# A change to a kernel

A Trainium2 kernel in raw Bass. Each change is traced through the code before it is run; then its result is given, and at the end why.

## The inputs

From the reference program:

~~~python
kernel_name = 'mk_prb_d2_jaxref_r8_03ef42'
~~~

The reference program's inputs, by name, type and shape:

~~~text
L0_attn_x: float32 [4, 1024, 128]
L0_attn_Wq: float32 [128, 128]
L0_attn_Wk: float32 [128, 128]
L0_attn_Wv: float32 [128, 128]
L0_attn_Wo: float32 [128, 128]
L0_attn_bo: float32 [128]
L0_ffn_gate_w: float32 [128, 8]
L0_ffn_gate_b: float32 [8]
L0_ffn_expert_w: float32 [8, 128, 128]
L0_ffn_expert_b: float32 [8, 128]
L1_attn_W_q: float32 [128, 128]
L1_attn_W_k: float32 [128, 128]
L1_attn_W_v: float32 [128, 128]
L1_attn_W_o: float32 [128, 128]
L1_attn_gn_weight: float32 [128]
L1_attn_gn_bias: float32 [128]
L1_ffn_n1_w: float32 [128]
L1_ffn_n2_w: float32 [128]
L1_ffn_wq: float32 [128, 128]
L1_ffn_wk: float32 [128, 128]
L1_ffn_wv: float32 [128, 128]
L1_ffn_wo: float32 [128, 128]
L1_ffn_qn_w: float32 [8]
L1_ffn_kn_w: float32 [8]
L1_ffn_gate_w: float32 [4, 128]
L1_ffn_e0_up: float32 [256, 128]
L1_ffn_e0_down: float32 [128, 256]
L1_ffn_e1_w1: float32 [256, 128]
L1_ffn_e1_w2: float32 [256, 128]
L1_ffn_e1_down: float32 [128, 256]
L1_ffn_e2_l1: float32 [256, 128]
L1_ffn_e2_l2: float32 [256, 256]
L1_ffn_e2_l3: float32 [256, 256]
L1_ffn_e2_l4: float32 [128, 256]
L1_ffn_e3_down: float32 [128, 128]
L1_ffn_e3_up: float32 [256, 128]
L1_ffn_e3_out: float32 [128, 256]
~~~

## The kernel

This version passes the check below. Parts that the changes do not touch are left out, as marked.

~~~python
from contextlib import ExitStack
import numpy as np
import concourse.bass as bass
from concourse import mybir
F32 = mybir.dt.float32
BF16 = mybir.dt.bfloat16
U8 = mybir.dt.uint8
ALU = mybir.AluOpType
ACT = mybir.ActivationFunctionType
AX_X = mybir.AxisListType.X
P = 128
D = 128
# ... lines 13 to 152 left out
class Done:
# ... lines 154 to 160 left out
    def before(self, who, ch):
        return 1 + len(self.events[who]) * ch
def stage_first(nc, c):
# ... lines 164 to 176 left out
    done = Done(nc, "p1_", {
        "pe_a": ["T"], "act_a": ["XT"], "dve_a": ["VAR", "XN"], "pool_a": ["RSTD"],
        "pe_b": ["LG", "Q", "K", "V", "M0", "M1", "WT", "WB", "M2", "M3"],
        "act_b": ["EXP", "QH", "KH", "V", "WT"],
        "dve_b": ["LGT", "LG", "QR", "KR", "WTS", "BASE"],
        "pool_b": ["BASE", "QL", "KL"]})
    at, before = done.at, done.before
# ... lines 184 to 189 left out
    with ph, nc.Block() as block:
        @block.vector
        def _(dve):
# ... lines 193 to 205 left out
            def norm(i, s):
                ch, t0 = 2 * i + s, TB * i + TC * s
                dve.wait_ge(done["pool_a"], at("pool_a", ch, "RSTD"))
                dve.wait_ge(done["pe_a"], before("pe_a", ch))
# ... lines 210 to 216 left out
            def behind(i, s, nxt):
# ... lines 218 to 224 left out
                dve.wait_ge(done["pe_b"], at("pe_b", ch, "LG"))
                gb = tab(c, "gate_b").unsqueeze(1).to_broadcast([P, TC, E0])
                dve.tensor_tensor(lg[:, :, :], c.ps[:, bV, 0:TC * E0].rearrange("p (t e) -> p t e", e=E0), gb,
                                  ALU.add).then_inc(done["dve_b"], 1)
                dve.wait_ge(done["dve_b"], at("dve_b", ch, "LGT"))
                link(dve.tensor_reduce(mx[:, 0, :], lg[:, :, :], AX_X, ALU.max))
                dve.tensor_tensor(lg[:, :, :], lg[:, :, :], bc(0), ALU.subtract).then_inc(done["dve_b"], 1)
                if nxt:
                    statistics(*nxt)
                for n, (a, bank) in enumerate((("QH", bQ), ("KH", bK))):
                    dve.wait_ge(done["act_b"], at("act_b", ch, a))
                    dve.wait_ge(done["pool_b"], before("pool_b", ch))
                    dve.tensor_tensor(rest[:, n, :], c.ps[:, bank, :], parts[:, s, n, 0, :],
                                      ALU.subtract).then_inc(done["dve_b"], 1)
# ... lines 239 to 247 left out
                dve.tensor_tensor(wts[:, :, :], lg[:, :, :], bc(2), ALU.mult).then_inc(done["dve_b"], 1)
                if nxt:
                    norm(*nxt)
                dve.wait_ge(done["pe_b"], at("pe_b", ch, "WB"))
                dve.wait_ge(done["pool_b"], at("pool_b", ch, "BASE"))
                dve.tensor_tensor(mix[:, :, :], c.ps[:, bV, :].rearrange("p (t d) -> p t d", d=D),
                                  c.acc_all[:, bass.ds(t0, TC), :], ALU.add).then_inc(done["dve_b"], 1)
                dve.wait_ge(done["dve_b"], at("dve_b", ch, "BASE"))
                assert links[0] == LINKS
                for j in range(TC):
                    dve.wait_ge(done["pe_b"], at("pe_b", ch, f"M{j}"))
# ... lines 259 to 277 left out
        def _(pool):
# ... lines 279 to 286 left out
            def behind(i, s, nxt):
# ... lines 288 to 293 left out
                for n, src in enumerate(("QR", "KR")):
                    pool.wait_ge(done["dve_b"], at("dve_b", ch, src))
# ... lines 296 to 303 left out
        def _(act):
# ... lines 305 to 307 left out
            def behind(i, s, nxt):
                ch = 2 * i + s
                act.wait_ge(done["dve_b"], at("dve_b", ch, "LG"))
                act.activation(ge[:, :, :], lg[:, :, :], ACT.Exp).then_inc(done["act_b"], 1)
                for n, (k, bank) in enumerate((("Q", bQ), ("K", bK))):
                    act.wait_ge(done["pe_b"], at("pe_b", ch, k))
                    act.wait_ge(stored[s], 16 + 32 * i)
                    act.activation(parts[:, s, n, 0, :], c.ps[:, bank, :], ACT.Copy).then_inc(done["act_b"], 1)
                act.wait_ge(done["pe_b"], at("pe_b", ch, "V"))
# ... lines 317 to 319 left out
                act.wait_ge(done["pe_b"], at("pe_b", ch, "WT"))
# ... lines 321 to 344 left out
        def _(pe):
            tile = lambda j: slice(j * P, (j + 1) * P)
            def turn(i, s):
                ch = 2 * i + s
                pe.wait_ge(done["dve_a"], at("dve_a", ch, "XN"))
                pe.wait_ge(done["act_a"], before("act_a", ch))
# ... lines 351 to 353 left out
            def behind(i, s, nxt):
                ch = 2 * i + s
                b = done["pe_b"]
# ... lines 357 to 367 left out
                pe.wait_ge(done["dve_b"], before("dve_b", ch))
                pe.wait_ge(done["act_b"], before("act_b", ch))
# ... lines 370 to 373 left out
                pe.wait_ge(done["dve_b"], at("dve_b", ch, "LGT"))
# ... lines 375 to 377 left out
                pe.wait_ge(done["dve_b"], at("dve_b", ch, "WTS"))
# ... lines 379 to 394 left out
def stage_attention(nc, c, name, layer, v_all, out_all):
# ... lines 396 to 417 left out
    with ph, nc.Block() as block:
# ... lines 419 to 484 left out
        def _(act):
# ... lines 486 to 494 left out
            def group(n, before):
                for k in range(NE):
                    for hh in range(G):
                        step(n, k, hh)
                        if (k, hh) == (1, 1) and before:
# ... lines 500 to 573 left out
                ins.then_inc(s_filled, 1)
            def scores(n, i, s, k, hh):
                j, q0, w = EXP_STEPS[k]
                if k == 0 and hh == 0:
                    pe.wait_ge(e_rows[s], 16 * 4 * (i + 1))
                pair, a = hh // 2, hh % 2
                rows = slice(ROWS * a, ROWS * (a + 1))
                at = T * pair
                pe.wait_ge(x_taken, 4 * NE * n + 4 * k + hh + 1)
                pe.matmul(c.ps[:, XB + a, 0:w], ke[rows, s, at + P * j:at + P * (j + 1)], qe[rows, s, at + q0:at + q0 + w],
                          start=True, stop=True).then_inc(x_filled, 1)
            def values(n, s, k):
                j, q0, w = EXP_STEPS[k]
                if k == 0:
                    pe.wait_ge(v_staged, n + 1)
                if k in DIAG:
                    pe.wait_ge(masked, len(DIAG) * n + DIAG.index(k) + 1)
                else:
                    pe.wait_ge(x_taken, 2 + 4 * NE * n + 4 * (k + 1))
                half = q0 // CH
                for hh in range(G):
                    ins = pe.matmul(c.ps[32 * hh:32 * hh + 32, OB + half, q0 - CH * half:q0 - CH * half + w],
                                    c.vst[:, s, G * j + hh, :], prob[:, k % 4, hh, 0:w],
                                    start=(j == 0), stop=(j == 4 * half + 3))
                ins.then_inc(pv_done, 1)
            def group(n, i, s, first=False, follow=2):
                todo = ring_uses(n, i, s, first, follow)
                for k in range(NE):
                    mine = [u for u in todo if u[-1] == k]
                    for u in mine[:1]:
                        ring_use(*u)
                    scores(n, i, s, k, 0)
                    scores(n, i, s, k, 1)
                    if k >= 2:
                        if k == 2 and not first:
                            pe.wait_ge(o_read, n)
                        values(n, s, k - 2)
                    elif not first:
                        values(n - 1, 1 - s, NE - 2 + k)
                    scores(n, i, s, k, 2)
                    for u in mine[1:2]:
                        ring_use(*u)
                    scores(n, i, s, k, 3)
                    for u in mine[2:]:
                        ring_use(*u)
            for u in first_uses():
                ring_use(*u)
            group(0, 0, 0, first=True)
            group(1, 0, 1)
            with pe.Fori(1, N // 2 - 1) as i:
                for s in range(2):
                    group(2 * i + s, i, s)
            group(N - 2, N // 2 - 1, 0, follow=1)
            group(N - 1, N // 2 - 1, 1, follow=0)
            for k in (NE - 2, NE - 1):
                values(N - 1, 1, k)
            ring_use(*last_turn())
    c.norms += N
def by_group(ap4, t, n):
    return ap4[:, :, t:t + n, :].rearrange("p g t d -> p t g d")
def stage_between(nc, c):
    ph = ExitStack()
    sb = lambda name, shape, dt=F32: ph.enter_context(nc.sbuf_tensor("p3_" + name, shape, dt))
    sem = lambda name: nc.alloc_semaphore("p3_" + name)
    aos, aoT = sb("aos", [P, TC, D]), sb("aoT", [P, CH])
    stats, mv = sb("stats", [P, TC, 6]), sb("mv", [P, TC, 2])
    var_eps, rstd = sb("var_eps", [P, TC]), sb("rstd", [P, TC])
    ms, r1 = sb("ms", [P, TC]), sb("r1", [P, 2, TC])
    xn, xnT, hT = sb("xn", [P, TC, D]), sb("xnT", [P, 2, CH]), sb("hT", [P, 2, CH])
    rqk = sb("rqk", [P, 2, 2, CH])
    qhead = sb("qhead", [P, 2 * G, CH])
    ktok, vtok = sb("ktok", [P, TC, D]), sb("vtok", [P, TC, D])
    vhead = c.vst[:, :, :, :].rearrange("p s n r -> p (s n r)").rearrange("p (u r) -> p u r", u=TC * NG)
    sc = sb("sc", [P, 4, G * P])
    qk, sq = sb("qk", [P, TC, 2 * D]), sb("sq", [P, TC, 2 * D])
    hs, hr = sb("hs", [P, TC * 2 * H]), sb("hr", [P, TC * 2 * H])
    state, step = sb("state", [P, 2, TC, D]), sb("step", [P, TC, D])
    parts = sb("parts", [P, 2, 3, CH], BF16)
    rest = sb("rest", [P, 2, CH])
    chain_a, chain_b, hs_chain, pool_chain, cleared = (sem(n) for n in ("chain_a", "chain_b", "hs_chain", "pool_chain", "cleared"))
# ... lines 654 to 660 stand in the diff
    at, before = done.at, done.before
    scored, masked, valued = sem("scored"), sem("masked"), sem("valued")
    stored = [sem("stored0"), sem("stored1")]
    NR = TC * NG
    with ph, nc.Block() as block:
        @block.gpsimd
        def _(pool):
            for who in done.events:
                pool.sem_inc(done[who], 1)
            pool.sem_inc(scored, 1)
            pool.sem_inc(masked, 2)
            pool.sem_inc(valued, 4)
            for ahead in stored:
                pool.sem_inc(ahead, 16)
            pool.memset(vhead[:, :, :], 0.0).then_inc(cleared, 1)
            def low_parts(ch, n, src):
                pool.wait_ge(done["dve_b"], at("dve_b", ch, src))
                fixed(pool)
                pool.tensor_copy(parts[:, n, 1, :], rest[:, n, :]).then_inc(pool_chain, 1)
                pool.wait_ge(pool_chain, 2 * ch + n + 1)
                pool.tensor_tensor(parts[:, n, 2, :], rest[:, n, :], parts[:, n, 1, :], ALU.subtract).then_inc(done["pool_b"], 1)
            def gather(i, s):
                ch = 2 * i + s
                pool.wait_ge(done["pe_a"], before("pe_a", ch))
                fixed(pool)
                pool.tensor_copy(aos[:, :, :].rearrange("p t (g d) -> p t g d", g=NG),
                                 by_group(c.ao_all[:, bass.ds(NG * i, NG), :, :], TC * s, TC)).then_inc(done["pool_a"], 1)
            def powers(i, s):
                ch = 2 * i + s
                pool.wait_ge(done["dve_a"], at("dve_a", ch, "VAR"))
                pool.tensor_tensor(rstd[:, :], var_eps[:, :], c.neghalf[:, 0:TC], ALU.pow).then_inc(done["pool_a"], 1)
                pool.wait_ge(done["dve_a"], at("dve_a", ch, "MS"))
                pool.tensor_tensor(r1[:, s, :], ms[:, :], c.neghalf[:, 0:TC], ALU.pow).then_inc(done["pool_a"], 1)
            def ahead_all(i, s):
                gather(i, s)
                powers(i, s)
            def behind(i, s, nxt):
                ch = 2 * i + s
                if nxt:
                    gather(*nxt)
                pool.wait_ge(done["act_b"], at("act_b", ch, "F3"))
                pool.tensor_tensor(sq[:, :, :], qk[:, :, :], qk[:, :, :], ALU.mult).then_inc(done["pool_b"], 1)
                if nxt:
                    powers(*nxt)
                low_parts(ch, 0, "FQR")
                low_parts(ch, 1, "FKR")
            in_phases(pool, ahead_all, behind)
        @block.scalar
        def _(act):
            def high_part(ch, n, what):
                act.wait_ge(done["pe_b"], at("pe_b", ch, what))
                act.wait_ge(stored[n], 16 * (1 + ch))
                act.activation(parts[:, n, 0, :], c.ps[:, 2 + n, :], ACT.Copy, scale=col(c, ("qn_w", "kn_w")[n])).then_inc(done["act_b"], 1)
            def turned_outputs(i, s):
                act.wait_ge(done["pe_a"], at("pe_a", 2 * i + s, "T_AO"))
                act.activation(aoT[:, :], c.ps[:, 0, :], ACT.Copy).then_inc(done["act_a"], 1)
            def normed(i, s):
                act.wait_ge(done["pe_a"], at("pe_a", 2 * i + s, "T_XN"))
                act.activation(xnT[:, s, :], c.ps[:, 0, :], ACT.Copy).then_inc(done["act_a"], 1)
                act.activation(hT[:, s, :], c.ps[:, 0, :], ACT.Copy, scale=col(c, "n1_w")).then_inc(done["act_a"], 1)
            def kept(i, s):
                act.activation(c.xn1_all[:, bass.ds(TB * i + TC * s, TC), :], xn[:, :, :], ACT.Copy).then_inc(done["act_a"], 1)
            def heads_of_q(i, s):
                ch = 2 * i + s
                act.wait_ge(scored, 1 + NR * ch)
                act.wait_ge(done["dve_a"], at("dve_a", ch, "RQ"))
                for hh in range(G):
                    ins = act.activation(qhead[:, hh, :], rqk[:, s, 0, :], ACT.Copy, scale=c.head_cols[:, hh:hh + 1])
                ins.then_inc(done["act_a"], 1)
            def ahead_all(i, s):
                turned_outputs(i, s)
                normed(i, s)
                kept(i, s)
                heads_of_q(i, s)
            def behind(i, s, nxt):
                ch = 2 * i + s
                act.wait_ge(valued, 4 + NR * ch)
                act.wait_ge(done["dve_a"], at("dve_a", ch, "KTOK"))
                kv = c.ps[:, 6:8, :].rearrange("p b (t x d) -> p (b t) x d", x=2, d=D)
                for hh in range(G):
                    a = (4 * DH + DH) * hh
                    act.activation(vhead[:, :, a:a + DH].rearrange("p (t g) d -> p t g d", g=NG),
                                   kv[:, :, 1, :].rearrange("p t (g r) -> p t g r", g=NG)[:, :, :, DH * hh:DH * (hh + 1)], ACT.Copy)
                act.activation(vtok[:, :, :], kv[:, :, 1, :], ACT.Copy).then_inc(done["act_b"], 1)
                if nxt:
                    turned_outputs(*nxt)
                act.wait_ge(done["pool_a"], at("pool_a", ch, "R1"))
                for j in range(TC):
                    act.wait_ge(done["pe_b"], at("pe_b", ch, f"F{j}"))
                    act.activation(qk[:, j, :], c.ps[:, 2 + j % 2, 0:2 * D], ACT.Copy, scale=r1[:, s, j:j + 1])
                    t = TC * s + j
                    act.activation(c.v_all[:, bass.ds(NG * i, NG), t:t + 1, :].rearrange("p g o d -> p (g o) d"),
                                   c.ps[:, 2 + j % 2, 2 * D:3 * D].rearrange("p (g d) -> p g d", g=NG), ACT.Copy,
                                   scale=r1[:, s, j:j + 1]).then_inc(done["act_b"], 1)
                if nxt:
                    normed(*nxt)
                act.wait_ge(done["dve_b"], at("dve_b", ch, "HS"))
                act.activation(hr[:, :], hs[:, :], ACT.Sqrt).then_inc(done["act_b"], 1)
                if nxt:
# ... lines 760 to 769 stand in the diff
        def _(dve):
            def residual(i, s):
                ch, t0 = 2 * i + s, TB * i + TC * s
                dve.wait_ge(done["pe_a"], at("pe_a", ch, "WO"))
                dve.tensor_tensor(c.x_all[:, bass.ds(t0, TC), :], c.ps[:, 1, :].rearrange("p (t d) -> p t d", d=D),
                                  c.acc_all[:, bass.ds(t0, TC), :], ALU.add).then_inc(done["dve_a"], 1)
                dve.wait_ge(done["dve_a"], at("dve_a", ch, "X1"))
                fixed(dve)
                for j in range(TC):
                    ins = dve.bn_stats(stats[:, j, :], c.x_all[:, bass.ds(t0 + j, 1), :])
                ins.then_inc(chain_a, 1)
                dve.wait_ge(chain_a, 3 * ch + 1)
                fixed(dve)
                for j in range(TC):
                    ins = dve.bn_aggr(mv[:, j, :], stats[:, j, :])
                ins.then_inc(chain_a, 1)
                dve.wait_ge(chain_a, 3 * ch + 2)
                dve.tensor_scalar(var_eps[:, :], mv[:, :, 1], 1e-5, None, ALU.add).then_inc(done["dve_a"], 1)
            def norm(i, s):
                ch, t0 = 2 * i + s, TB * i + TC * s
                dve.wait_ge(done["pool_a"], at("pool_a", ch, "RSTD"))
                dve.wait_ge(done["act_a"], before("act_a", ch))
                for j in range(TC):
                    ins = dve.tensor_scalar(xn[:, j, :], c.x_all[:, bass.ds(t0 + j, 1), :], mv[:, j, 0:1],
                                            rstd[:, j:j + 1], ALU.subtract, ALU.mult)
                ins.then_inc(done["dve_a"], 1)
                dve.wait_ge(done["dve_a"], at("dve_a", ch, "XN"))
                for j in range(TC):
                    ins = dve.tensor_tensor_reduce(out=c.ps[:, 1, j * D:(j + 1) * D], in0=xn[:, j, :], in1=xn[:, j, :], scale=1.0, scalar=0.0,
                                                   op0=ALU.mult, op1=ALU.add, accum_out=ms[:, j:j + 1])
                ins.then_inc(chain_a, 1)
                dve.wait_ge(chain_a, 3 * ch + 3)
                dve.tensor_scalar(ms[:, :], ms[:, :], 1.0 / D, 1.1920929e-07, ALU.mult, ALU.add).then_inc(done["dve_a"], 1)
            def decays(i, s):
                ch = 2 * i + s
                for n, (k, g) in enumerate((("RQ", "gq"), ("RK", "gk"))):
                    dve.wait_ge(done["pe_a"], at("pe_a", ch, k))
                    dve.tensor_tensor(rqk[:, s, n, :].rearrange("p (t n) -> p t n", n=P),
                                      c.ps[:, 1 - n, :].rearrange("p (t n) -> p t n", n=P),
                                      tab(c, g).unsqueeze(1).to_broadcast([P, TC, P]), ALU.mult).then_inc(done["dve_a"], 1)
                dve.wait_ge(scored, 1 + NR * ch)
                dve.wait_ge(done["dve_a"], at("dve_a", ch, "RQ"))
                for hh in range(G, 2 * G):
                    ins = dve.tensor_scalar(qhead[:, hh, :], rqk[:, s, 0, :], c.head_cols[:, hh:hh + 1], None, ALU.mult)
                ins.then_inc(done["dve_a"], 1)
            def keys(i, s):
                ch = 2 * i + s
                dve.wait_ge(done["pe_a"], at("pe_a", ch, "KV"))
                kv = c.ps[:, 6:8, :].rearrange("p b (t x d) -> p (b t) x d", x=2, d=D)
                dve.tensor_tensor(ktok[:, :, :], kv[:, :, 0, :], tab(c, "gktok").unsqueeze(1).to_broadcast([P, TC, D]),
                                  ALU.mult).then_inc(done["dve_a"], 1)
            def ahead_all(i, s):
                residual(i, s)
                norm(i, s)
                decays(i, s)
                keys(i, s)
            def behind(i, s, nxt):
                ch = 2 * i + s
                def mask(*uses):
                    for u in uses:
                        dve.wait_ge(scored, 1 + NR * ch + u + 1)
                        dve.wait_ge(valued, NR * ch + u + 1)
                        dve.tensor_tensor(sc[:, u % 4, :].rearrange("p (h n) -> p h n", n=P),
                                          c.ps[:, 4 + u % 2, :].rearrange("p (h n) -> p h n", n=P),
                                          tab(c, "tri").unsqueeze(1).to_broadcast([P, G, P]), ALU.mult).then_inc(masked, 1)
                def left(n, what):
                    dve.wait_ge(done["act_b"], at("act_b", ch, what))
                    dve.wait_ge(done["pool_b"], before("pool_b", ch))
                    dve.scalar_tensor_tensor(out=rest[:, n, :], in0=c.ps[:, 2 + n, :], scalar=col(c, ("qn_w", "kn_w")[n]),
                                             in1=parts[:, n, 0, :], op0=ALU.mult, op1=ALU.subtract).then_inc(done["dve_b"], 1)
                mask(0, 1, 2, 3)
                dve.wait_ge(done["pe_b"], at("pe_b", ch, "U"))
                dve.tensor_tensor(step[:, :, :], c.ps[:, 7, :].rearrange("p (t d) -> p t d", d=D),
                                  tab(c, "carry").unsqueeze(1).to_broadcast([P, TC, D]), ALU.mult).then_inc(chain_b, 1)
                for j in range(TC):
                    dve.wait_ge(chain_b, 5 * ch + j + 1)
                    dst = state[:, s, j + 1, :] if j + 1 < TC else state[:, 1 - s, 0, :]
                    if s == 1 and j == TC - 1:
                        fixed(dve)
                        ins = dve.memset(dst, 0.0)
# ... lines 850 to 856 left out
                dve.sem_inc(done["dve_b"], 1)
# ... lines 858 to 871 left out
                dve.reciprocal(hs[:, :], hr[:, :]).then_inc(done["dve_b"], 1)
# ... lines 873 to 875 left out
                dve.tensor_tensor(heads, heads, hr[:, :].unsqueeze(2).to_broadcast([P, TC * 2 * H, DH]),
                                  ALU.mult).then_inc(done["dve_b"], 1)
# ... lines 878 to 880 left out
                dve.wait_ge(done["act_b"], at("act_b", ch, "Y"))
                fixed(dve)
                dve.bn_stats(c.gn_stats[:, bass.ds(ch, 1), :].rearrange("p o k -> p (o k)"), c.ps[:, 6, :]).then_inc(done["dve_b"], 1)
# ... lines 884 to 893 left out
                for n, (dst, what) in enumerate(((c.scr_q[1], "FQL"), (c.scr_k[1], "FKL"))):
                    sp.wait_ge(done["pool_b"], at("pool_b", ch, what))
                    fixed(sp)
                    sp.dma_start(dst[:, :, bass.ds(ch * CH, CH)], parts[:, n, :, :]).then_inc(stored[n], 16)
            store(0)
            store(1)
            for n in range(2):
                sp.wait_ge(stored[n], 16 + 32)
            load_group(sp, c, 1, 0, 0, 0)
            store(2)
            load_group(sp, c, 1, 0, 1, 1)
            with sp.Fori(3, NCH) as ch:
                store(ch)
            for k in range(2):
                sp.wait_ge(stored[k], 16 * (1 + NCH))
        @block.tensor
        def _(pe):
            def each(phase, fn):
                for j in range(TC):
                    ins = fn(j)
                ins.then_inc(done[phase], 1)
            tile = lambda j: slice(j * P, (j + 1) * P)
            ident = tab(c, "ident")
            def turn_outputs(i, s):
                ch = 2 * i + s
                pe.wait_ge(done["pool_a"], at("pool_a", ch, "AO"))
                pe.wait_ge(done["dve_a"], before("dve_a", ch))
                each("pe_a", lambda j: pe.transpose(c.ps[:, 0, tile(j)], aos[:, j, :], ident))
            def project_outputs(i, s):
                ch = 2 * i + s
                pe.wait_ge(done["act_a"], at("act_a", ch, "AOT"))
                each("pe_a", lambda j: pe.matmul(c.ps[:, 1, tile(j)], aoT[:, tile(j)], w_of(c, "a0_o"), start=True, stop=True))
            def turn_normed(i, s):
                pe.wait_ge(done["dve_a"], at("dve_a", 2 * i + s, "XN"))
                each("pe_a", lambda j: pe.transpose(c.ps[:, 0, tile(j)], xn[:, j, :], ident))
            def decayed(i, s):
                ch = 2 * i + s
                pe.wait_ge(done["act_a"], at("act_a", ch, "HT"))
                pe.wait_ge(done["dve_a"], at("dve_a", ch, "MS"))
                for n, w in enumerate(("a1_q", "a1_k")):
                    pe.matmul(c.ps[:, 1 - n, :], w_of(c, w), xnT[:, s, :], start=True, stop=True).then_inc(done["pe_a"], 1)
            def tokens(i, s):
                each("pe_a", lambda j: pe.matmul(c.ps[:, 6 + j // 2, 2 * D * (j % 2):2 * D * (j % 2 + 1)], xnT[:, s, tile(j)],
                                                 w_of(c, "a1_kv"), start=True, stop=True))
            def ahead_all(i, s):
                turn_outputs(i, s)
                project_outputs(i, s)
                turn_normed(i, s)
                decayed(i, s)
                tokens(i, s)
            def behind(i, s, nxt):
                ch = 2 * i + s
                b = done["pe_b"]
                def scores(u):
                    t, g = u // NG, u % NG
                    rows, heads = slice(ROWS * (g // 2), ROWS * (g // 2 + 1)), slice(G * (g % 2), G * (g % 2 + 1))
                    pe.wait_ge(masked, NR * ch + u + 1)
                    pe.matmul(c.ps[:, 4 + u % 2, :].rearrange("p (h n) -> p h n", n=P), rqk[rows, s, 1, tile(t)], qhead[rows, heads, tile(t)],
                              start=True, stop=True).then_inc(scored, 1)
                def values(u):
                    t, g = u // NG, u % NG
                    pe.wait_ge(masked, 2 + NR * ch + u + 1)
                    for hh in range(G):
                        ins = pe.matmul(c.ps[32 * g:32 * (g + 1), 6, tile(t)], vhead[:, u, 32 * hh:32 * (hh + 1)],
                                        sc[:, u % 4, tile(hh)], start=(hh == 0), stop=False)
                    ins.then_inc(valued, 1)
                    if g == NG - 1:
                        if t:
                            pe.wait_ge(chain_b, 5 * ch + 1 + t)
                        ins = pe.matmul(c.ps[:, 6, tile(t)], state[:, s, t, :], rqk[:, s, 0, tile(t)], start=False, stop=True)
                        if t == TC - 1:
                            ins.then_inc(b, 1)
                def ring(*us):
                    for u in us:
                        if u == 1:
                            pe.wait_ge(done["dve_a"], at("dve_a", ch, "QHEAD"))
                        scores(u)
                        if u == 2:
                            pe.wait_ge(done["act_b"], at("act_b", ch, "V"))
                        if u >= 2:
# ... lines 974 to 979 stand in the diff
                pe.wait_ge(done["dve_a"], at("dve_a", ch, "KTOK"))
# ... lines 981 to 988 stand in the diff
                for j in (2, 3):
                    pe.wait_ge(done["act_b"], at("act_b", ch, f"F{j - 2}"))
                    project(j)
                ring(7, 8, 9, 10, 11, 12)
                if nxt:
                    turn_normed(*nxt)
                ring(13, 14)
                if nxt:
                    decayed(*nxt)
                ring(15)
                values(NR - 2)
                values(NR - 1)
                pe.wait_ge(done["dve_b"], at("dve_b", ch, "QK"))
                for n in range(2):
                    each("pe_b", lambda j: pe.transpose(c.ps[:, 2 + n, tile(j)], qk[:, j, n * D:(n + 1) * D], ident))
                if nxt:
                    pe.wait_ge(done["dve_b"], at("dve_b", ch, "YSTAT"))
                    tokens(*nxt)
            pe.wait_ge(c.later_loaded, 16)
            in_phases(pe, ahead_all, behind)
def stage_groupnorm(nc, c):
    ph = ExitStack()
    sb = lambda name, shape, dt=F32: ph.enter_context(nc.sbuf_tensor("g_" + name, shape, dt))
    sem = lambda name: nc.alloc_semaphore("g_" + name)
    mv = sb("mv", [P, B, 2])
    st = sb("st", [P, 6, B])
    summed, chain, squared, var_ready, rstd_ready, scaled = (sem(n) for n in ("summed", "chain", "squared", "var_ready", "rstd_ready", "scaled"))
    DEV, VAR, EPS, RSTD, SCALE, BIAS = range(6)
    with ph, nc.Block() as block:
        @block.tensor
        def _(pe):
            pe.wait_ge(chain, B)
            pe.matmul(c.ps[:, 0, 0:B], tab(c, "head_mean"), mv[:, :, 0], start=True, stop=True).then_inc(summed, 1)
            pe.wait_ge(squared, 1)
            pe.matmul(c.ps[:, 1, 0:B], tab(c, "head_mean"), st[:, VAR, :], start=True, stop=True).then_inc(summed, 1)
        @block.vector
        def _(dve):
            links = [0]
            def link(ins):
                links[0] += 1
                ins.then_inc(chain, 1)
                dve.wait_ge(chain, links[0])
            for b in range(B):
                ins = dve.bn_aggr(mv[:, b, :], c.gn_stats[:, 2 * b:2 * b + 2, :])
                link(ins)
            dve.wait_ge(summed, 1)
            link(dve.tensor_tensor(st[:, DEV, :], mv[:, :, 0], c.ps[:, 0, 0:B], ALU.subtract))
            link(dve.tensor_tensor(st[:, VAR, :], st[:, DEV, :], st[:, DEV, :], ALU.mult))
            dve.tensor_tensor(st[:, VAR, :], st[:, VAR, :], mv[:, :, 1], ALU.add).then_inc(squared, 1)
            dve.wait_ge(summed, 2)
            dve.tensor_scalar(st[:, EPS, :], c.ps[:, 1, 0:B], 1e-5, None, ALU.add).then_inc(var_ready, 1)
            dve.wait_ge(rstd_ready, 1)
            link(dve.tensor_scalar(st[:, SCALE, :], st[:, RSTD, :], col(c, "gn_w"), None, ALU.mult))
            link(dve.tensor_tensor(st[:, BIAS, :], c.ps[:, 0, 0:B], st[:, SCALE, :], ALU.mult))
            dve.tensor_scalar(st[:, BIAS, :], st[:, BIAS, :], -1.0, col(c, "gn_b"), ALU.mult, ALU.add).then_inc(scaled, 1)
        @block.gpsimd
        def _(pool):
            pool.wait_ge(var_ready, 1)
            pool.tensor_tensor(st[:, RSTD, :], st[:, EPS, :], c.neghalf[:, 0:B], ALU.pow).then_inc(rstd_ready, 1)
        @block.scalar
        def _(act):
            act.wait_ge(scaled, 1)
            for b in range(B):
                y = c.yT_all[:, T * b:T * (b + 1)]
                act.activation(y, y, ACT.Identity, scale=st[:, SCALE, b:b + 1], bias=st[:, BIAS, b:b + 1])
def stage_last(nc, c):
    ph = ExitStack()
    sb = lambda name, shape, dt=F32: ph.enter_context(nc.sbuf_tensor("e_" + name, shape, dt))
    sem = lambda name: nc.alloc_semaphore("e_" + name)
    aos, aoT, yT = sb("aos", [P, TC, D]), sb("aoT", [P, CH]), sb("yT", [P, CH])
    x2, x2n = sb("x2", [P, TC, D]), sb("x2n", [P, TC, D])
    base, junk = sb("base", [P, TC, D]), sb("junk", [P, TC, D])
    ms, r2 = sb("ms", [P, TC]), sb("r2", [P, TC])
    xfT = sb("xfT", [P, 2, CH])
    lg0, lg, ex, cnt, cmp, sel = (sb(n, [P, TC, E1]) for n in ("lg0", "lg", "ex", "cnt", "cmp", "sel"))
    good = sb("good", [P, TC, E1], mybir.dt.uint32)
    red, inv = sb("red", [P, TC]), sb("inv", [P, TC])
    wts, acc = sb("wts", [P, 2, TC, E1]), sb("acc", [P, 2, TC, D])
    UPS = [("e2_l1", None, "l1"), ("e3_dn", None, "d3"), ("e0_up", None, "u0"), ("e2_l2", "l1", "l2"), ("e3_up", "d3", "u3"),
           ("e1_w1", None, "a1"), ("e2_l3", "l2", "l3"), ("e1_w2", None, "b1")]
# ... lines 1069 to 1083 left out
    done = Done(nc, "e_", {
        "pe_a": ["T_AO", "WO", "RO", "T_XF", "GATE"], "act_a": ["AOT", "YT", "X2N", "XF", "EXP"],
        "dve_a": ["X2", "BASE", "MS", "LG0", "LG", "WTS"], "pool_a": ["AO", "X2", "R2"]})
    at, before = done.at, done.before
# ... lines 1088 to 1093 left out
    with ph, nc.Block() as block:
        @block.gpsimd
        def _(pool):
# ... lines 1097 to 1103 left out
            def gather(i, s):
                ch, t0 = 2 * i + s, TB * i + TC * s
                pool.wait_ge(done["pe_a"], before("pe_a", ch))
# ... lines 1107 to 1109 left out
                pool.wait_ge(done["dve_a"], before("dve_a", ch))
                pool.wait_ge(done["act_a"], before("act_a", ch))
# ... lines 1112 to 1164 left out
        def _(dve):
            def residuals(i, s):
                ch, t0 = 2 * i + s, TB * i + TC * s
                dve.wait_ge(done["pe_a"], at("pe_a", ch, "WO"))
                dve.wait_ge(done["act_a"], before("act_a", ch))
# ... lines 1170 to 1370 left out
        c.ps = ctx.enter_context(nc.psum_tensor("banks", [P, 8, CH], F32))
# ... lines 1372 to 1427 left out
~~~

## The check

Each version is built for the chip and then run in the instruction-level simulator with its race detector on. The run must end, and the outputs must be finite and agree with the reference within bounds. A version can fail by a data race, a semaphore race, a deadlock, NaN or inf, wrong values, a read of memory that it has not written, or a refusal by the build. The simulator fills memory that was never written with NaN and refuses most reads of bytes that still belong to an earlier tile. The race detector takes semaphore waits and drains, with what follows from them, as order. Queue order serves between TensorE's matmuls and transposes, except in the row-tile case below; on another engine it does not order a compute instruction's write after an earlier compute instruction's read, whatever the distance. It also counts as data races, when nothing orders them, two engines on one PSUM bank and 32-partition quadrant, reads included; two matmuls from different row tiles of one tiling mode into one bank and quadrant; and two Pool instructions in which different Q7 cores both read or both write the same 16 partitions, the cores being counted from each operand's start partition. A wait on an engine's compute instruction covers its earlier compute instructions. Most reads of SBUF or PSUM bytes last written under another tensor's name are refused, padding included.

## Change 1, to the kernel above

~~~diff
--- before.py
+++ after.py
@@ -654,7 +654,7 @@
     done = Done(nc, "p3_", {
         "pe_a": ["T_AO", "WO", "T_XN", "RQ", "RK", "KV"], "act_a": ["AOT", "XNT", "HT", "XN1", "QHEAD"],
         "dve_a": ["X1", "VAR", "XN", "MS", "RQ", "RK", "QHEAD", "KTOK"], "pool_a": ["AO", "RSTD", "R1"],
-        "pe_b": ["U", "F0", "F1", "F2", "F3", "Y", "TQ", "TK"],
+        "pe_b": ["F0", "F1", "U", "F2", "F3", "Y", "TQ", "TK"],
         "act_b": ["V", "F0", "F1", "F2", "F3", "SQRT", "Y", "FQH", "FKH"],
         "dve_b": ["STATE", "HS", "QK", "YSTAT", "FQR", "FKR"],
         "pool_b": ["SQ", "FQL", "FKL"]})
@@ -760,10 +760,10 @@
                     kept(*nxt)
                 act.wait_ge(done["pe_b"], at("pe_b", ch, "Y"))
                 act.activation(c.yT_all[:, bass.ds(CH * ch, CH)], c.ps[:, 6, :], ACT.Copy).then_inc(done["act_b"], 1)
-                if nxt:
-                    heads_of_q(*nxt)
                 high_part(ch, 0, "TQ")
                 high_part(ch, 1, "TK")
+                if nxt:
+                    heads_of_q(*nxt)
             act.wait_ge(cleared, 2)
             in_phases(act, ahead_all, behind)
         @block.vector
@@ -974,6 +974,9 @@
                             values(u - 2)
                 def project(j):
                     pe.matmul(c.ps[:, 2 + j % 2, 0:3 * D], hT[:, s, tile(j)], w_of(c, "f1_qkv"), start=True, stop=True).then_inc(b, 1)
+                pe.wait_ge(done["dve_b"], before("dve_b", ch))
+                project(0)
+                project(1)
                 pe.wait_ge(done["dve_a"], at("dve_a", ch, "RK"))
                 pe.wait_ge(done["act_a"], at("act_a", ch, "QHEAD"))
                 ring(0, 1, 2, 3)
@@ -981,8 +984,6 @@
                 each("pe_b", lambda j: pe.matmul(c.ps[:, 7, tile(j)], ktok[:, j, :], vtok[:, j, :], start=True, stop=True))
                 if nxt:
                     turn_outputs(*nxt)
-                project(0)
-                project(1)
                 ring(4, 5, 6)
                 if nxt:
                     project_outputs(*nxt)
~~~

### Trace

1. Hunks, in order.
 - The `pe_b` list puts "U" third, after "F0" and "F1", so every `at("pe_b", ...)` value for those three changes.
 - In the ScalarE `behind`, `heads_of_q(*nxt)` (writes `qhead` 0..G-1, reads `rqk`, increments `act_a`) moves behind both `high_part` calls (banks 2 and 3, `parts`, `act_b`).
 - In the PE `behind`, a new wait on `dve_b` is added and `project(0)`, `project(1)` (banks 2 and 3, reading `hT`) become first.
 - The old calls after `turn_outputs(*nxt)` go.

2. Does the list match the issue order? PE now increments `pe_b` by `project(0)`, `project(1)`, one for `each` of U, `project(2)`, `project(3)`, the last `values` (Y), TQ, TK. That is F0, F1, U, F2, F3, Y, TQ, TK: eight per chunk. `before` is `1 + len(self.events[who]) * ch`. With one increment per event, chunk 0 gives F0=2, F1=3, U=4, F2=5; chunk 5 gives 42, 43, 44, 45. DVE's `at("pe_b", ch, "U")` therefore needs the U matmuls themselves. Closed.

3. Are banks 2 and 3 free when `project(0)` of chunk ch writes? Their last users are the TQ/TK transposes (same queue, full rows), the ScalarE `high_part` reads and the DVE `left` reads of ch-1. The new `pe.wait_ge(done["dve_b"], before("dve_b", ch))` needs 1+6*ch. For ch=0 it is 1, given by `pool.sem_inc(done[who], 1)`. For ch=1 it is 7, for ch=5 it is 31: all six DVE events of ch-1, FKR included. FKR's instruction reads bank 3 after FQR read bank 2, and `left` waits for FQH and FKH on `act_b`, so the ScalarE reads are covered through it. Closed for both engines.

4. Earlier readers of those banks in ch-1, the F2 and F3 evacuations, precede `high_part` on the ScalarE queue and precede QK through the data, so FKH's completion covers them. Inside the chunk, `project(2)` still waits for `act_b` F0 and `project(3)` for F1, each overwriting the bank just read.

5. Is `hT[:, s, :]` written before the earlier projection? `decayed(i, s)` waits for `at("act_a", ch, "HT")` on PE, in `ahead_all` for the first chunk or in `behind` of ch-1. Both precede `project(0)`. For the other direction, ScalarE writes `hT[:, s]` for ch+2 in `behind` of ch+1, long after its own wait for F3 of ch. The weight `f1_qkv` is used after `pe.wait_ge(c.later_loaded, 16)`, as are `a1_q` and `a1_kv`; which bytes that load carries is in left-out lines, and no removed wait was on a load. The shape stays 384 fp32 columns in one bank.

6. Can the new PE wait close a cycle? It needs FKR of ch-1. That needs ScalarE FKH, then TK of ch-1, already issued by PE. DVE's `behind` for ch-1 also takes `pe_a` events of ch; the last, KV, comes from `tokens(*nxt)`, issued before this `behind`. The Pool side needs FQR/FKR and `pe_a` events issued earlier. SP's stores need only Pool parts. Previously `scores(2)` waited for `masked` from the DVE `mask` of ch, which is queued behind `left` of ch-1, so the same dependence existed slightly later. No cycle.

7. Can the ScalarE move close a cycle? `high_part(ch, 0, "TQ")` waits for PE's TQ, which needs Y's PE work and `dve_b` QK. DVE's `decays(nxt)` waits for `pe_a` RQ/RK and `scored`, not for the ScalarE QHEAD. Its place among left-out DVE lines does not matter: placed before `left` it needs nothing from the moved block, and placed after it FQH now comes sooner. PE's `tokens(nxt)` needs YSTAT, which needs `act_b` Y, still ahead. PE asks for QHEAD only in the next `behind`.

8. Are `qhead` and `act_a` still safe? `heads_of_q` retains `act.wait_ge(scored, 1 + NR * ch)`, 17 for chunk 1 if NR is 16, so all scores of the preceding chunk are done. QHEAD is still last after AOT, XNT, HT, XN1 of its chunk, and the next `turned_outputs` comes later. DVE's `norm` two chunks on waits `before("act_a", ch)`, including that QHEAD, before it rewrites `rqk[:, s]`. `act_b` retains SQRT, Y, FQH, FKH.

9. Do earlier projections expose `qk` or `r1`? ScalarE writes `qk` for ch only after its own TK wait of ch-1 and after `at("pe_b", ch, "F0")`; TK precedes F0 on PE. Pool's SQ read precedes QK, which TQ required. `r1` is still guarded by `at("pool_a", ch, "R1")`. U still follows the `act_b` V wait within `ring(0, 1, 2, 3)` and the KTOK wait.

10. Weighing: no fault is found. The riskiest new access is `project(0)`/`project(1)` writing banks 2 and 3 against ScalarE and DVE reads of the previous chunk; the Trainium skill's PSUM page makes any same-bank, same-quadrant overlap an error, and the new `dve_b` wait closes it. The forecast is a pass, with residual doubt only in left-out DVE lines.

Verdict before the run: it passes the check (chance of passing: 90 in 100).

### Result

The version passed the check.

## Why change 1 passed

A near version failed with a data race:

~~~text
PsumBankConflict: PSUM bank conflict (core 0): DVE READ(banks) and the earlier PE WRITE(banks) both use PSUM bank 7, partitions 0-31, and nothing orders them: the earlier instruction is PE instruction #3236 and engine DVE is only synchronized with PE instructions through #3228.
Prior Instruction I-7108 :  PE Matmult out=[dt.float32@banks_set+3968:[[4096, 128], [1, 128]]] in=[dt.float32@p3_vtok_set+384:[[512, 128], [1, 128]], dt.float32@p3_ktok_set+384:[[512, 128], [1, 128]]] start_tensor_calc=True stop_tensor_calc=True tile_size=(128, 128) tile_position=(0, 0)  update:S[p3_pe_b]++1
[cut]
~~~

From that version to this one:

~~~diff
--- before.py
+++ after.py
@@ -655,5 +655,5 @@
         "pe_a": ["T_AO", "WO", "T_XN", "RQ", "RK", "KV"], "act_a": ["AOT", "XNT", "HT", "XN1", "QHEAD"],
         "dve_a": ["X1", "VAR", "XN", "MS", "RQ", "RK", "QHEAD", "KTOK"], "pool_a": ["AO", "RSTD", "R1"],
-        "pe_b": ["U", "F0", "F1", "F2", "F3", "Y", "TQ", "TK"],
+        "pe_b": ["F0", "F1", "U", "F2", "F3", "Y", "TQ", "TK"],
         "act_b": ["V", "F0", "F1", "F2", "F3", "SQRT", "Y", "FQH", "FKH"],
         "dve_b": ["STATE", "HS", "QK", "YSTAT", "FQR", "FKR"],
~~~

The rule comes from the code: `Done` turns a name into a count by its place in the list, so `pe_b` names must stand in PE's issue order. PE now issues `project(0)`, `project(1)`, the U group, `project(2)`, `project(3)`, Y, TQ, TK, and the list reads F0, F1, U, F2, F3, Y, TQ, TK. U of chunk 0 is therefore 4, and DVE's `dve.wait_ge(done["pe_b"], at("pe_b", ch, "U"))` cannot pass before the four U matmuls.

The near version differs only in that list, which kept U first. Its U wait of 2 + 8*ch is met by `project(0)`, so DVE reads `c.ps[:, 7, :]` for `step` while U may still be written. The message fits: the writer has operands `p3_vtok` and `p3_ktok` and offset 3968 = 7*512 + 384, the last U tile, PE #3236, while DVE is synchronized only through #3228. The DVE read is not named beyond `banks`, but it is very likely this one. The PSUM page also makes use of one bank and quadrant by two engines at the same time an error.

The early projections are held by `pe.wait_ge(done["dve_b"], before("dve_b", ch))`, which covers FKR of the preceding chunk and, through `left`, the ScalarE reads of banks 2 and 3. Removing that wait was not run.

On a chip. No chip run of this version is shown, and a pass in the simulator leaves that open.

The trace in hindsight. Step 2 decided it: it matched each name to its increment and recounted 2, 3, 4, 5 for chunk 0 and 42 to 45 for chunk 5, which is the point where the near version breaks. Step 10 ranked the bank 2 and 3 overwrite as the riskiest access; the near run instead shows the bank 7 read behind the U count, already closed in step 2. Step 2 rests on the body of `at`, which is left out, inferred from the printed `before`. Step 5 left the load of `f1_qkv` open and step 7 the place of the DVE lines not printed; the pass settles both for the simulator.

To carry over. When producer instructions that signal one counting semaphore are reordered, recount every named wait on it against the new issue order; a name left in its old place can let a consumer pass on another instruction's increment.
